# A change to a kernel

A Trainium2 kernel in raw Bass. Each change is traced through the code before it is run; then its result is given, and at the end why.

## The inputs

From the reference program:

~~~python
kernel_name = 'mk_gnn_resnorm_d1_gnn_r8_99b27d'
_drawn_inputs = setup_inputs
def setup_inputs(seed: int=0):
    np.random.seed(seed)
    _w = jnp.asarray
    def _rec_inputs():
        import jax
        import jax.numpy as jnp
        _gk = jax.random.key(seed)
        x = -0.0003713 + 1 * jax.random.normal(jax.random.fold_in(_gk, 1), (6250, 128), jnp.float32)
        _s = jax.random.randint(jax.random.fold_in(_gk, 2), (100000,), 0, 6250, jnp.int32)
        _d = jax.random.randint(jax.random.fold_in(_gk, 3), (100000,), 0, 6250, jnp.int32)
        _loop = jnp.arange(6250, dtype=jnp.int32)
        src = jnp.concatenate([_s, _d, _loop])
        dst = jnp.concatenate([_d, _s, _loop])
        _o = jnp.argsort(dst, stable=True)
        src = src[_o]
        dst = dst[_o]
        edge_attr_128 = 5.93493e-05 + 1.00006 * jax.random.normal(jax.random.fold_in(_gk, 11), (206250, 128), jnp.float32)
        return (x, src, dst, edge_attr_128)
    x, src, dst, edge_attr_128 = _rec_inputs()
    def _L0_gnn_setup():
        import jax, jax.numpy as jnp
        import numpy as np
        N_NODES = 12500
        N_EDGES = 75000
        HIDDEN = 128
        key = jax.random.key(seed)
        ks = jax.random.split(key, 12)
        s = 0.05
        x = jax.random.normal(ks[0], (N_NODES, HIDDEN), dtype=jnp.float32)
        edge_index = jax.random.randint(ks[1], (2, N_EDGES), 0, N_NODES, dtype=jnp.int64)
        edge_features = jax.random.normal(ks[2], (N_EDGES, HIDDEN), dtype=jnp.float32)
        global_feat = jax.random.normal(ks[3], (1, HIDDEN), dtype=jnp.float32)
        W_c = jax.random.normal(ks[4], (3 * HIDDEN, HIDDEN), dtype=jnp.float32) * s
        b_c = jnp.zeros((HIDDEN,), dtype=jnp.float32)
        W1 = jax.random.normal(ks[5], (HIDDEN, HIDDEN), dtype=jnp.float32) * s
        b1 = jnp.zeros((HIDDEN,), dtype=jnp.float32)
        W2 = jax.random.normal(ks[6], (HIDDEN, HIDDEN), dtype=jnp.float32) * s
        b2 = jnp.zeros((HIDDEN,), dtype=jnp.float32)
        W3 = jax.random.normal(ks[7], (HIDDEN, HIDDEN), dtype=jnp.float32) * s
        b3 = jnp.zeros((HIDDEN,), dtype=jnp.float32)
        return {'x': x, 'edge_index': edge_index, 'edge_features': edge_features, 'global_feat': global_feat, 'W_c': W_c, 'b_c': b_c, 'W1': W1, 'b1': b1, 'W2': W2, 'b2': b2, 'W3': W3, 'b3': b3}
    _L0_gnn_all = _L0_gnn_setup()
    _L0_gnn_in = {k: v for k, v in _L0_gnn_all.items() if k in ('global_feat', 'W_c', 'b_c', 'W1', 'b1', 'W2', 'b2', 'W3', 'b3')}
    del _L0_gnn_all
    return {'x': x, 'src': src, 'dst': dst, 'edge_attr_128': edge_attr_128, 'L0_gnn_global_feat': _L0_gnn_in['global_feat'], 'L0_gnn_W_c': _L0_gnn_in['W_c'], 'L0_gnn_b_c': _L0_gnn_in['b_c'], 'L0_gnn_W1': _L0_gnn_in['W1'], 'L0_gnn_b1': _L0_gnn_in['b1'], 'L0_gnn_W2': _L0_gnn_in['W2'], 'L0_gnn_b2': _L0_gnn_in['b2'], 'L0_gnn_W3': _L0_gnn_in['W3'], 'L0_gnn_b3': _L0_gnn_in['b3']}
def setup_inputs(seed=0):
    import zlib
    import numpy as np
    out = dict(_drawn_inputs(seed))
    spreads = {'L0_gnn_b_c': (0.0, 0.8),
     'L0_gnn_b1': (0.0, 0.8),
     'L0_gnn_b2': (0.0, 0.303),
     'L0_gnn_b3': (0.0, 0.1)}
    factors = {}
    for name, (base, spread) in spreads.items():
        noise = np.random.default_rng([zlib.crc32(name.encode()), seed]).standard_normal(out[name].shape)
        drawn = base * np.exp(spread * noise) if base else spread * noise
        out[name] = jnp.asarray(drawn.astype(out[name].dtype))
    for name, factor in factors.items():
        out[name] = (out[name] * factor).astype(out[name].dtype)
    return out
~~~

## The kernel

This version passes the check below. Parts that the changes do not touch are left out, as marked.

~~~python
import concourse.bass as bass
# ... lines 2 to 8 stand in the diff
    P = 128
    N, D = x.shape
    E = src.shape[0]
    TP = 128
    COLS = E // TP
    REST = E - COLS * TP
    TILES = COLS + 1
    ROWS = 3
    TPB = 2
    NBAT = TILES // TPB
    SLOTS = 120
    K = -(-N // P)
    KS = K + 1
    ROWF = D + 1
    BLK = ROWS * ROWF
    CB = 4
# ... lines 25 to 31 stand in the diff
    JB = -(-NBAT // STREAMS) * STREAMS
    TURNS = JB // STREAMS
    HALF = JB // 2
    GAP = ROWS
# ... lines 36 to 43 stand in the diff
    TSHIFT = 9
    assert TROWS == 1 << TSHIFT
    STEPS = -(-((E + K * (STREAMS * GAP + TROWS - 1)) // TROWS) // MS) * MS
    SURE = -(-(E + K * STREAMS * GAP) // TROWS)
    MOST = (E + K * (STREAMS * GAP + TROWS - 1)) // TROWS
    SPARE = 512
    SPT = 4
    SPARES = -(-(MOST - SURE) // SPT)
    END_GAP = GAP - 1 + QR
    FAR = (SPT * SPARES + 1) * TROWS
    JUNK = (MOST + 2) * TROWS + FAR + STREAMS * SPARE
    DROWS = JUNK + TROWS
    UNIT = 3
    RUNITS = ROWF // UNIT
    assert ROWF % UNIT == 0 and SLOTS * ROWS + ROWS <= SPARE and DROWS * RUNITS < 1 << 24 and STEPS <= 512
    NP_ = 125
# ... lines 60 to 69 left out
    with ctx:
        def sb(name, shape, dt=fp32):
            return ctx.enter_context(nc.sbuf_tensor(name, shape, dt))
        def sem(name):
            return ctx.enter_context(nc.semaphore(name))
        ident = sb("ident", [P, P + 1])
        tri = sb("tri", [P, P])
        tri16 = sb("tri16", [P, P], f16)
        ones16 = sb("ones16", [P, P], f16)
        tri_at16 = sb("tri_at16", [P, ODD + P], f16)
        ident2_16 = sb("ident2_16", [P, 2, K], f16)
        keys_k = sb("keys_k", [P, K], f16)
        block_no = sb("block_no", [P, P], f16)
        slot_no = sb("slot_no", [P, ROWS, SLOTS], f16)
        node_no = sb("node_no", [P, P], f16)
        tile_no = sb("tile_no", [P, STEPS], f16)
        part_row = sb("part_row", [P, 1])
        gap_rows = sb("gap_rows", [P, 1])
        far_rows = sb("far_rows", [P, 1])
        back_no = sb("back_no", [P, 1])
# ... lines 90 to 97 stand in the diff
        def carve(words, dt=fp32):
            a = arena[:, at[0]:at[0] + words]
            at[0] += words
            return a if dt == fp32 else a.bitcast(dt)
        ids_i = carve(TILES, i32)
        local1 = carve(TILES)
        key16 = carve(TILES // 2, f16)
        feat = carve(XS * CB * TPB * ROWF).rearrange("p (s t f) -> p s t f", s=XS, f=ROWF)
        perm = carve(4 * TPB * ROWS * SLOTS).rearrange("p (s t n) -> p s t n", s=4, t=TPB)
        rows = carve(STREAMS * BLK).rearrange("p (s n) -> p s n", s=STREAMS)
        border = carve(JB)
# ... lines 109 to 120 stand in the diff
        small = sb("small", [P, 12])
        small_i = sb("small_i", [P, 2], i32)
        small16 = sb("small16", [P, 1], f16)
# ... lines 124 to 128 left out
        spare_at = sb("spare_at", [P, SPARES], i32)
        end_now = sb("end_now", [P, 1], i32)
        spare_now = sb("spare_now", [P, 1], i32)
# ... lines 132 to 139 stand in the diff
        members = sb("members", [P, MS, QR * ROWF])
        mark = sb("mark", [P, 4, QR, P])
        staged = sb("staged", [P, 4, P])
# ... lines 143 to 157 left out
        ones = sb("ones", [1, P])
# ... lines 159 to 169 left out
        mv = sb("mv", [P, 2, CH, 2])
        var = sb("var", [P, 2, CH])
        logv = sb("logv", [P, 2, CH])
# ... lines 173 to 184 stand in the diff
        masks_set = sem("masks_set")
        tables16_set = sem("tables16_set")
        shifted = sem("shifted")
        keys_made = sem("keys_made")
        local_a = sem("local_a")
        local_made = sem("local_made")
        hot_counts_made = sem("hot_counts_made")
        hot_counted = sem("hot_counted")
# ... lines 193 to 199 stand in the diff
        boff1_made = sem("boff1_made")
        gaps_added = sem("gaps_added")
        scanned = sem("scanned")
# ... lines 203 to 205 left out
        base_a = sem("base_a")
# ... lines 207 to 209 left out
        rise_done = sem("rise_done")
        goto_a = sem("goto_a")
        starts_made = sem("starts_made")
        window_done = sem("window_done")
        window_made = sem("window_made")
        gap_at_made = sem("gap_at_made")
        diagonal_made = sem("diagonal_made")
        ends_done = sem("ends_done")
        ends_copied = sem("ends_copied")
        end_a = sem("end_a")
# ... lines 220 to 226 stand in the diff
        ends_zeroed = sem("ends_zeroed")
        spares_zeroed = sem("spares_zeroed")
        feats_loaded = [sem(f"feats_loaded{s}") for s in range(2)]
        rest_loaded = sem("rest_loaded")
        locals_set = sem("locals_set")
        hot_made = sem("hot_made")
        ranked = sem("ranked")
        picked_made = sem("picked_made")
        slot_made = sem("slot_made")
        perm_made = sem("perm_made")
        moved = sem("moved")
# ... lines 238 to 244 stand in the diff
        marked = sem("marked")
        apart_made = sem("apart_made")
        last_marked = sem("last_marked")
# ... lines 248 to 253 left out
        ones_set = sem("ones_set")
# ... lines 255 to 284 left out
        def wait(eng, s, value):
            if not isinstance(value, int) or value > 0:
                eng.wait_ge(s, value)
        def halves(a):
            return [a[:, h * HALF:(h + 1) * HALF] for h in range(2)]
        def chunk_batches(c):
            return min(CB, NBAT - c * CB)
        block = ctx.enter_context(nc.Block())
        @block.sync
        def _(sp):
# ... lines 295 to 304 left out
            sp.wait_ge(zeros_set, 1)
            sp.dma_start(buckets[MOST * TROWS:STEPS * TROWS, :].rearrange("(p r) f -> p (r f)", p=P),
                         zero_src[:, 0:(STEPS - MOST) * QR * ROWF]).then_inc(last_zeroed, 16)
            for s in range(XS, 2 * XS):
                sp.wait_ge(moved, (s + 1 - XS) * CB)
                load(s, s - XS, s // 2)
            with sp.Fori(2, BODIES) as i:
                for s in range(XS):
                    sp.wait_ge(moved, i * BODY + (s + 1 - XS) * CB)
                    load(i * XS + s, s, i * (XS // 2) + s // 2)
            for c in range(BODIES * XS, CHUNKS):
                sp.wait_ge(moved, (c + 1 - XS) * CB)
                if c < CHUNKS - 1:
                    load(c, c % XS, c // 2)
            s, n = c % XS, (NBAT - c * CB) * TPB - 1
            sp.wait_ge(feats_loaded[s % 2], c // 2 * 16)
# ... lines 321 to 327 stand in the diff
                sp.dma_start(members[:, m, :],
                             buckets[bass.ds(s * TROWS, TROWS), :].rearrange("(p r) f -> p (r f)", r=QR))\
                  .then_inc(members_loaded[m], 16)
# ... lines 331 to 335 left out
            with sp.Fori(1, STEPS // MS) as i:
                for m in range(MS):
                    sp.wait_ge(summed, i * MS + (m + 1 - MS))
                    load_members(i * MS + m, m)
            for c, (t0, nt) in enumerate(chunks):
                sp.wait_ge(normed, t0 + nt)
# ... lines 342 to 345 left out
            sp.wait_ge(out_sent, 32 * NCH)
        @block.gpsimd
        def _(pool):
# ... lines 349 to 368 stand in the diff
            pool.affine_select(out=ident[:, :], in_=ident[:, :], compare_op=ALU.not_equal, fill=1.0, base=-1,
                               pattern=[[1, P + 1]], channel_multiplier=-1).then_inc(masks_set, 1)
            pool.affine_select(out=gap_rows[:, :], in_=gap_rows[:, :], compare_op=ALU.not_equal,
# ... lines 372 to 395 stand in the diff
                pool.wait_ge(end_taken, i + 1)
                if not isinstance(i, int):
                    pool.nop(nofuse=True)
                pool.indirect_dma_start(
                    units, bass.IndirectOffsetOnAxis(ap=end_now[:, :], axis=0),
                    zero_src[:, 0:QR * ROWF], None).then_inc(ends_zeroed, 16)
            def spare_tiles(i):
                wait(pool, spares_zeroed, i * 16)
                pool.tensor_copy(spare_now[:, :], spare_at[:, bass.ds(i, 1)]).then_inc(spare_taken, 1)
# ... lines 405 to 407 left out
                pool.indirect_dma_start(
                    units, bass.IndirectOffsetOnAxis(ap=spare_now[:, :], axis=0),
                    zero_src[:, :], None).then_inc(spares_zeroed, 16)
            def scatter(g, c, s, b):
                o = s % 2 * CB + b
# ... lines 413 to 418 stand in the diff
                    units, bass.IndirectOffsetOnAxis(ap=index[0:SLOTS, s, b:b + 1], axis=0),
                    rows[0:SLOTS, o, :], None).then_inc(scattered[o], 16)
# ... lines 421 to 451 left out
            def normalise(c):
                t0, nt = chunks[c]
                pool.wait_ge(shift_ready, c + 1)
                for t in range(nt):
                    part = xn[:, (t0 + t) * D:(t0 + t + 1) * D]
# ... lines 457 to 461 left out
        def _(dve):
# ... lines 463 to 466 left out
            for h in range(2):
# ... lines 468 to 471 left out
                dve.tensor_copy(key16[0:TP, a:b], local1.bitcast(i32)[0:TP, a:b]).then_inc(keys_made, 1)
            def masks():
                dve.wait_ge(masks_set, 4)
                dve.wait_ge(ones_set, 9)
                eye = ident[:, 1:P + 1]
                dve.tensor_copy(tri16[:, :], tri[:, :]).then_inc(tables16_set, 1)
# ... lines 478 to 508 stand in the diff
            dve.wait_ge(gaps_added, 1)
            by_list, incl_by_list = (a[0:KS, :].rearrange("p (c s) -> p s c", s=STREAMS) for a in (count_f, incl_f))
            for o in range(STREAMS):
                wait(dve, scanned, o)
                dve.tensor_tensor_scan(incl_by_list[:, o, :], tmp_f[0:KS, 0:TURNS], by_list[:, o, :],
                                       0.0 if o == 0 else incl_by_list[:, o - 1, TURNS - 1:TURNS],
                                       ALU.mult, ALU.add).then_inc(scanned, 1)
            dve.wait_ge(scanned, STREAMS)
# ... lines 517 to 522 left out
            dve.tensor_copy(small16[0:KS, 0:1], small_i[0:KS, 0:1]).then_inc(tiles_made, 1)
            dve.wait_ge(base_done, 1)
            dve.tensor_copy(small[0:KS, 0:1], ps[0:KS, SMALL, 0:1]).then_inc(base_a, 1)
# ... lines 526 to 530 left out
            dve.tensor_scalar(gap_at[0:K, :], incl_f[0:K, JB - STREAMS:JB], small[0:K, 2:3], float(RUNITS),
                              ALU.add, ALU.mult).then_inc(gap_at_made, 1)
            dve.wait_ge(base_made, 2)
            dve.scalar_tensor_tensor(tmp_f[0:KS, :], incl_f[0:KS, :], small[0:KS, 1:2], count_f[0:KS, :],
                                     ALU.add, ALU.subtract).then_inc(places_a, 1)
            dve.tensor_copy(small[0:KS, 5:6], small_i[0:KS, 0:1]).then_inc(base_a, 1)
            dve.wait_ge(base_a, 2)
            dve.tensor_tensor(small[0:KS, 3:4], small[0:KS, 0:1], small[0:KS, 5:6], ALU.add).then_inc(base_a, 1)
            dve.tensor_tensor(small[0:KS, 4:5], small[0:KS, 2:3], incl_f[0:KS, JB - 1:JB], ALU.add).then_inc(base_a, 1)
            dve.wait_ge(base_a, 4)
            eye = ident[0:KS, 1:KS + 1]
            dve.tensor_scalar(diagonal[0:KS, 0, :], eye, small[0:KS, 3:4], float(TROWS), ALU.mult, ALU.mult)\
               .then_inc(diagonal_made, 1)
            dve.tensor_scalar(diagonal[0:KS, 1, :], eye, small[0:KS, 4:5], None, ALU.mult).then_inc(diagonal_made, 1)
# ... lines 545 to 571 stand in the diff
                dve.wait_ge(end_a, 1)
                dve.scalar_tensor_tensor(end_f[:, 1, :], tile_ends[:, 1, :], float(GAP - 1), end_f[:, 0, :],
                                         ALU.add, ALU.is_le).then_inc(end_b, 1)
                dve.tensor_scalar(spare_at[:, :], spare_no[:, :], tile_ends[:, 0, K - 1:K], float(RUNITS), ALU.add, ALU.mult)\
                   .then_inc(end_at_made, 1)
                dve.tensor_scalar(end_f[:, 0, :], end_f[:, 0, :], junk_no[:, :], None, ALU.subtract).then_inc(end_a, 1)
                dve.wait_ge(end_a, 2)
                dve.wait_ge(end_b, 1)
                dve.tensor_tensor(end_f[:, 0, :], end_f[:, 0, :], end_f[:, 1, :], ALU.mult).then_inc(end_c, 1)
# ... lines 581 to 593 stand in the diff
                wait(dve, slot_made, c)
                dve.tensor_tensor(picked[0:TP, 0:n, :],
                                  hotc[0:TP, s % 2, :, :, :].rearrange("p b t k -> p (b t) k")[:, 0:n, :],
# ... lines 597 to 599 left out
                wait(dve, perm_made, (c - 1) * (CB * TPB))
                dve.tensor_reduce(slot_f[0:TP, s % 2, 0:n], picked[0:TP, 0:n, :], AX.X, ALU.add).then_inc(slot_made, 1)
            def permutation(g, b, c, s):
                wait(dve, moved, g - 3)
                if b == 0:
                    dve.wait_ge(slot_made, c + 1)
                for t in range(TPB):
# ... lines 607 to 640 stand in the diff
                if b == 2 and (not last or c + 1 < CHUNKS):
# ... lines 642 to 661 stand in the diff
            dve.tensor_tensor(x3, x3, b3all[0:NP_, :].unsqueeze(1).to_broadcast([NP_, NT, D]), ALU.add)\
               .then_inc(xb_ready, 1)
            def mark_nodes(s, m, turn):
                dve.wait_ge(members_loaded[m], turn * 16 + 16)
                wait(dve, summed, s - 3)
                for r in range(QR - 1):
                    last = dve.tensor_scalar(mark[:, m % 4, r, :], node_no[:, :],
                                             members[:, m, r * ROWF + D:(r + 1) * ROWF], None, ALU.is_equal)
                last.then_inc(marked, 1)
# ... lines 671 to 675 left out
            def softplus(layer, c):
                n = chunks[c][1] * NP_
                dve.wait_ge(log_done[layer], c + 1)
                dve.scalar_tensor_tensor(act_h[:, layer, c % 2, 0:n], act_z[:, layer, c % 2, 0:n], 0.0,
                                         act_a[:, layer, c % 2, 0:n], ALU.max, ALU.add).then_inc(hidden[layer], 1)
            def residual(c):
                t0, nt = chunks[c]
                part = xn[:, t0 * D:(t0 + nt) * D]
# ... lines 684 to 699 left out
            def rstd(c):
# ... lines 701 to 713 left out
                dve.tensor_tensor(r, sq, r0, ALU.mult).then_inc(rstd_ready, 1)
# ... lines 715 to 723 left out
        def _(act):
# ... lines 725 to 729 left out
                act.dma_start(c_sb[:, :], v.rearrange("(k a) -> k a", a=1)).then_inc(weights_loaded, 16)
            act.dma_start(b3row[:, :], b3.rearrange("(a k) -> a k", a=1)).then_inc(weights_loaded, 16)
# ... lines 732 to 746 stand in the diff
            def set_locals(c, s):
                wait(act, moved, (c + 1 - XS) * CB)
                n = (CB if not isinstance(c, int) else chunk_batches(c)) * TPB
                if not isinstance(c, int):
                    act.nop(nofuse=True)
                act.activation(feat[0:TP, s, 0:n, D], local1[0:TP, bass.ds(c * (CB * TPB), n)], ACT.Copy)\
                   .then_inc(locals_set, 1)
# ... lines 754 to 768 stand in the diff
                        take(i * BODY + (s * CB + b), b, i * XS + s, s, i * (XS // 2) + s // 2)
            take_body(0)
# ... lines 771 to 775 left out
            act.activation(wcT[:, :, :], ps[:, 4, 0:2 * D], ACT.Copy).then_inc(turned_w_copied, 1)
            act.wait_ge(const_c_done, 1)
            act.activation(const_c[:, :], ps[:, 6, 0:1], ACT.Identity, bias=col_bc[:, :]).then_inc(const_c_ready, 1)
            act.wait_ge(b3_spread, 1)
            act.activation(b3all[:, :], ps[:, 7, 0:D], ACT.Copy).then_inc(b3_ready, 1)
            act.wait_ge(folded, 1)
            act.activation(wxa[:, :, :], ps[:, 5, 2 * D:4 * D], ACT.Copy).then_inc(folded_ready, 1)
            act.wait_ge(const_1_done, 1)
            act.activation(const_1[:, :], ps[:, 6, 1:2], ACT.Identity, bias=col_b1[:, :]).then_inc(const_1_ready, 1)
            act.wait_ge(const_1_ready, 1)
            def log1p_exp(layer, c):
# ... lines 787 to 791 left out
                bias = (const_1, col_b2)[layer]
# ... lines 793 to 810 left out
            def last_apart(s, m, turn):
                act.wait_ge(members_loaded[m], turn * 16 + 16)
                wait(act, last_marked, s - 1)
                act.activation(apart[:, m % 2, :], node_no[:, :], ACT.Abs, scale=-1.0,
                               bias=members[:, m, QR * ROWF - 1:QR * ROWF]).then_inc(apart_made, 1)
# ... lines 816 to 820 left out
            def act_step(s, m, turn):
                ends = isinstance(s, int)
# ... lines 823 to 847 left out
        def _(pe):
            pe.wait_ge(bucket_set, 2)
            for k in range(K):
                pe.wait_ge(hot_counts_made, k + 1)
                for h in range(2):
                    n = (HALF, NBAT - HALF)[h]
                    for t in range(TPB):
                        mm = pe.matmul(ps[0:K, CNT + h, 0:n], to_bucket[0:TP, K - 1 - k:2 * K - 1 - k],
                                       of_bucket[0:TP, k % 3, h * HALF * TPB:(h * HALF + n) * TPB]
# ... lines 857 to 871 stand in the diff
            pe.matmul(ps[0:KS, SMALL, 0:1], tri16[0:KS, 0:KS], small16[0:KS, 0:1], start=True, stop=True)\
# ... lines 873 to 887 stand in the diff
                pe.wait_ge(hot_made, c + 1)
                wait(pe, slot_made, c - 1)
                out_ = ps[0:TP, RANK + s % 2, 0:n].rearrange("p (b t k) -> p b t k", b=nb, t=TPB)
# ... lines 891 to 896 left out
                for b in range(0, nb, 2):
                    mm = pe.matmul(out_[:, b:b + 2, :, :], pair16[:, bass.ds(c * (CB // 2) + b // 2, 1)].to_broadcast([P, TP]),
                                   ident2_16[:, :, :].unsqueeze(2).to_broadcast([P, 2, TPB, K]), start=False,
                                   stop=(b + 2 == nb))
                mm.then_inc(ranked, 1)
            def move(g, b, c, s, turn, at):
                if b == 0:
                    pe.wait_ge(feats_loaded[s % 2], turn * 16 + 16)
# ... lines 905 to 907 left out
                wait(pe, rows_ready, g - 3)
                pe.wait_ge(perm_made, g * TPB + TPB)
                for r in range(ROWS):
                    for t in range(TPB):
                        mm = pe.matmul(ps[0:SLOTS, MOVED + b, r * ROWF:(r + 1) * ROWF],
                                       perm[0:TP, b, t, r * SLOTS:(r + 1) * SLOTS],
# ... lines 914 to 942 stand in the diff
                        for b in range(CB):
                            work(i * BODY + j * (2 * CB) + (s * CB + b), b, i * XS + j * 2 + s, s,
                                 i * (XS // 2) + j, j * 2 + s)
# ... lines 946 to 948 left out
            pe.wait_ge(index_ready, CHUNKS)
            pe.wait_ge(slot_made, CHUNKS)
            eye = ident[:, 1:P + 1]
            pe.wait_ge(weights_loaded, 16 * 9)
            for part in range(2):
                mm = pe.matmul(ps[:, 4, part * D:(part + 1) * D], wc[:, part, :], eye, start=True, stop=True)
            mm.then_inc(turned_w, 1)
            pe.matmul(ps[:, 6, 0:1], wc[:, 2, :], col_glob[:, :], start=True, stop=True).then_inc(const_c_done, 1)
            pe.matmul(ps[:, 7, 0:D], ones[:, :], b3row[:, :], start=True, stop=True).then_inc(b3_spread, 1)
            pe.wait_ge(turned_w_copied, 1)
            for part in range(2):
                mm = pe.matmul(ps[:, 5, (2 + part) * D:(3 + part) * D], wcT[:, part, :], w1[:, :],
# ... lines 961 to 967 left out
            def sum_members(s, m):
# ... lines 969 to 971 left out
                for r in range(QR):
                    mm = pe.matmul(ps[:, m, 0:P], members[:, m, r * ROWF:r * ROWF + D], mark[:, m % 4, r, :],
# ... lines 974 to 996 left out
            def linear3(c):
                pe.wait_ge(hidden[1], c + 1)
                wait(pe, resid_done, c - 1)
                for t in range(chunks[c][1]):
                    mm = pe.matmul(ps[0:NP_, LIN3 + c % 2, t * D:(t + 1) * D],
# ... lines 1002 to 1030 left out
~~~

## The check

Each version is built for the chip and then run in the instruction-level simulator with its race detector on. The run must end, and the outputs must be finite and agree with the reference within bounds. A version can fail by a data race, a semaphore race, a deadlock, NaN or inf, wrong values, a read of memory that it has not written, or a refusal by the build. The simulator fills memory that was never written with NaN and refuses most reads of bytes that still belong to an earlier tile.

## Change 1, to the kernel above

~~~diff
--- before.py
+++ after.py
@@ -2,7 +2,7 @@
 from concourse import mybir
 from contextlib import ExitStack
 def gnn_bucketed_edge_sum_mlp_layernorm(nc, x, xT, src, feats, glob, W_c, b_c, W1, b1, W2, b2, W3, b3, out):
-    fp32, f16, bf16, i32 = mybir.dt.float32, mybir.dt.float16, mybir.dt.bfloat16, mybir.dt.int32
+    fp32, f16, i32 = mybir.dt.float32, mybir.dt.float16, mybir.dt.int32
     ALU = mybir.AluOpType
     ACT = mybir.ActivationFunctionType
     AX = mybir.AxisListType
@@ -25,7 +25,7 @@
     XS = 4
     BODY = CB * XS
     RS = 8
-    RC = 2
+    AHEAD = RS + 3
     BODIES = (NBAT - 1) // BODY
     CHUNKS = -(-NBAT // CB)
     STREAMS = 2 * CB
@@ -36,8 +36,7 @@
     ODD = 64
     assert NBAT * TPB == TILES and NBAT - HALF <= HALF <= 512
     assert (TP * TPB + K * (ROWS - 1)) // ROWS <= SLOTS <= P and ROWS * ROWF <= 512
-    THIRD = {2: 256, 3: 171}[ROWS]
-    assert all((n + ROWS - 1) * THIRD >> 9 == -(-n // ROWS) for n in range(TP * TPB + 1))
+    assert ROWS == 3
     MS = 8
     QR = 4
     TROWS = QR * P
@@ -90,8 +89,10 @@
         junk_no = sb("junk_no", [P, 1])
         spare_no = sb("spare_no", [P, SPARES])
         ones32 = sb("ones32", [P, P])
-        differ = sb("differ", [P, KS])
-        arena_words = max(2 * TILES + TILES // 2 + XS * CB * TPB * ROWF + 4 * TPB * ROWS * SLOTS + STREAMS * BLK + 6 * JB + STEPS,
+        differ = sb("differ", [P, P])
+        before16 = sb("before16", [P, P], f16)
+        zero_col = sb("zero_col", [P, 1])
+        arena_words = max(2 * TILES + TILES // 2 + XS * CB * TPB * ROWF + 4 * TPB * ROWS * SLOTS + STREAMS * BLK + 5 * JB + STEPS,
                           N + 3 * 4 * 4 * NP_)
         arena = sb("arena", [P, arena_words + 64])
         at = [0]
@@ -109,12 +110,11 @@
         count_f = carve(JB)
         incl_f = carve(JB)
         tmp_f = carve(JB)
-        tmp_i = carve(JB, i32)
         whole16 = carve(JB // 2, f16)
         pair16 = carve(HALF // 2, f16)
         starts16 = carve(-(-STEPS // 2), f16)[:, 0:STEPS]
         assert at[0] <= arena_words + 64
-        goto3 = sb("goto3", [P, JB, 3], bf16)
+        goto16 = sb("goto16", [P, JB], f16)
         hotc = sb("hotc", [P, 2, CB, TPB, K], f16)
         of_bucket = sb("of_bucket", [P, 3, TILES], f16)
         to_bucket = sb("to_bucket", [P, 2 * K - 1], f16)
@@ -132,8 +132,7 @@
         window = sb("window", [1, STEPS], i32)
         slot_f = sb("slot_f", [P, 2, CB * TPB])
         picked = sb("picked", [P, CB * TPB, K])
-        reach = sb("reach", [P, RC, CB, P], bf16)
-        index_f = sb("index_f", [P, 2, CB])
+        reach = sb("reach", [P, RS, P], f16)
         index = sb("index", [P, XS, CB], i32)
         sums = sb("sums", [P, KS * P])
         zero_src = sums[:, 0:SPT * QR * ROWF]
@@ -173,12 +172,13 @@
         guess = sb("guess", [P, 2, CH])
         newt = sb("newt", [P, 2, 3, CH])
         ps = ctx.enter_context(nc.psum_tensor("ps", [P, 8, 512], fp32))
-        CNT, BOFF, RISE, SMALL, WINDOW = 0, 2, 4, 6, 7
+        CNT, BOFF, RISE, SMALL, PAIRS, WINDOW = 0, 2, 0, 6, 7, 3
         MOVED, RANK, GOTO = 0, 4, 6
         LIN1, LIN2, LIN3 = 2, 4, 6
         ids_loaded = sem("ids_loaded")
         pads_set = sem("pads_set")
         iota_set = sem("iota_set")
+        zero_made = sem("zero_made")
         zeros_set = sem("zeros_set")
         consts_set = sem("consts_set")
         bucket_set = sem("bucket_set")
@@ -193,7 +193,6 @@
         counts_a = sem("counts_a")
         counts_b = sem("counts_b")
         thirds_a = sem("thirds_a")
-        thirds_b = sem("thirds_b")
         whole_made = sem("whole_made")
         boff_done = sem("boff_done")
         border_made = sem("border_made")
@@ -220,7 +219,6 @@
         end_b = sem("end_b")
         end_c = sem("end_c")
         end_at_made = sem("end_at_made")
-        gaps_zeroed = sem("gaps_zeroed")
         last_zeroed = sem("last_zeroed")
         end_taken = sem("end_taken")
         spare_taken = sem("spare_taken")
@@ -238,7 +236,6 @@
         rows_ready = sem("rows_ready")
         reach_made = sem("reach_made")
         reach_used = sem("reach_used")
-        index_a = sem("index_a")
         index_ready = sem("index_ready")
         scattered = [sem(f"scattered{o}") for o in range(STREAMS)]
         members_loaded = [sem(f"members_loaded{s}") for s in range(MS)]
@@ -321,7 +318,7 @@
             sp.dma_start(feat[0:REST, s, n, 0:D], feats[COLS * TP:E, :]).then_inc(rest_loaded, 16)
             sp.dma_start(feat[0:TP, s, 0:n, 0:D], feats_v[:, COLS - n:COLS, :]).then_inc(feats_loaded[s % 2], 16)
             for o in range(STREAMS):
-                sp.wait_ge(scattered[o], (NBAT - o + STREAMS - 1) // STREAMS * 16)
+                sp.wait_ge(scattered[o], (NBAT - o + STREAMS - 1) // STREAMS * 16 + 16)
             sp.wait_ge(ends_zeroed, 16 * BODIES)
             sp.wait_ge(spares_zeroed, 16 * SPARES)
             def load_members(s, m):
@@ -349,20 +346,11 @@
             pool.iota(ids_i[:, COLS:TILES], [[0, 1]], base=K * P, channel_multiplier=0).then_inc(pads_set, 1)
             pool.iota(keys_k[:, :], [[1, K]], base=0, channel_multiplier=0,
                       allow_small_or_imprecise_dtypes=True).then_inc(iota_set, 1)
-            pool.memset(sums[:, :], 0.0).then_inc(zeros_set, 1)
-            pool.memset(ones16[:, :], 1.0).then_inc(ones_set, 1)
-            pool.memset(ones[:, :], 1.0).then_inc(ones_set, 1)
-            pool.memset(ones32[:, :], 1.0).then_inc(ones_set, 1)
-            pool.memset(goto3[:, :, :], 0.0).then_inc(ones_set, 1)
-            pool.memset(count_f[:, :], 0.0).then_inc(ones_set, 1)
-            pool.memset(tmp_f[:, :], 1.0).then_inc(ones_set, 1)
-            pool.memset(border[:, :], 0.0).then_inc(ones_set, 1)
-            pool.memset(tri_at16[:, :], 0.0).then_inc(ones_set, 1)
-            pool.memset(ident2_16[:, :, :], 0.0).then_inc(ones_set, 1)
+            pool.memset(zero_col[:, :], 0.0).then_inc(zero_made, 1)
             pool.memset(tri[:, :], 1.0).then_inc(consts_set, 1)
             pool.memset(ident[:, :], 0.0).then_inc(consts_set, 1)
             pool.memset(gap_rows[:, :], float(GAP)).then_inc(consts_set, 1)
-            pool.memset(far_rows[:, :], 0.0).then_inc(consts_set, 1)
+            pool.memset(far_rows[:, :], -0.5 * ROWS).then_inc(consts_set, 1)
             pool.wait_ge(consts_set, 4)
             pool.affine_select(out=tri[:, :], in_=tri[:, :], compare_op=ALU.is_gt, fill=0.0, base=0,
                                pattern=[[1, P]], channel_multiplier=-1).then_inc(masks_set, 1)
@@ -372,24 +360,32 @@
                                fill=float(SPARE), base=-K, pattern=[[0, 1]], channel_multiplier=1)\
                 .then_inc(masks_set, 1)
             pool.affine_select(out=far_rows[:, :], in_=far_rows[:, :], compare_op=ALU.not_equal,
-                               fill=float(FAR), base=-K, pattern=[[0, 1]], channel_multiplier=1)\
+                               fill=FAR - 0.5 * ROWS, base=-K, pattern=[[0, 1]], channel_multiplier=1)\
                 .then_inc(masks_set, 1)
             for t, pattern, base, mult in (
                     (block_no[:, :], [[1, P]], 0, 0), (slot_no[:, :, :], [[1, ROWS], [ROWS, SLOTS]], 1, 0),
                     (node_no[:, :], [[1, P]], 1, 0), (tile_no[:, :], [[1, STEPS]], 0, 0),
-                    (part_row[:, :], [[0, 1]], 0, ROWS), (back_no[:, :], [[0, 1]], -QR, -QR),
+                    (part_row[:, :], [[0, 1]], 0, ROWS * RUNITS), (back_no[:, :], [[0, 1]], -QR, -QR),
                     (junk_no[:, :], [[0, 1]], JUNK, QR),
                     (spare_no[:, :], [[SPT * TROWS, SPARES]], 0, SPT * QR)):
                 pool.iota(t, pattern, base=base, channel_multiplier=mult,
                           allow_small_or_imprecise_dtypes=True).then_inc(iota_set, 1)
+            pool.memset(ones16[:, :], 1.0).then_inc(ones_set, 1)
+            pool.memset(ones[:, :], 1.0).then_inc(ones_set, 1)
+            pool.memset(ones32[:, :], 1.0).then_inc(ones_set, 1)
+            pool.memset(before16[:, :], 0.0).then_inc(ones_set, 1)
+            pool.memset(count_f[:, :], 0.0).then_inc(ones_set, 1)
+            pool.memset(tmp_f[:, :], 1.0).then_inc(ones_set, 1)
+            pool.memset(differ[:, :], 0.0).then_inc(ones_set, 1)
+            pool.memset(tri_at16[:, :], 0.0).then_inc(ones_set, 1)
+            pool.memset(ident2_16[:, :, :], 0.0).then_inc(ones_set, 1)
             pool.wait_ge(zeros_set, 1)
             pool.wait_ge(gap_at_made, 1)
             for o in range(STREAMS):
                 pool.indirect_dma_start(
                     units, bass.IndirectOffsetOnAxis(ap=gap_at[0:K, o:o + 1], axis=0),
-                    zero_src[0:K, 0:(GAP if o < STREAMS - 1 else END_GAP) * ROWF], None).then_inc(gaps_zeroed, 16)
+                    zero_src[0:K, 0:(GAP if o < STREAMS - 1 else END_GAP) * ROWF], None).then_inc(scattered[o], 16)
             pool.wait_ge(last_zeroed, 16)
-            pool.wait_ge(gaps_zeroed, 16 * STREAMS)
             def end_of_bucket(i):
                 wait(pool, ends_zeroed, i * 16)
                 pool.tensor_copy(end_now[:, :], end_at[:, bass.ds(i, 1)]).then_inc(end_taken, 1)
@@ -413,6 +409,8 @@
                 if b == 0:
                     pool.wait_ge(index_ready, c + 1)
                 pool.wait_ge(rows_ready, g + 1)
+                if isinstance(g, int) and g < STREAMS:
+                    pool.wait_ge(scattered[o], 16)
                 if not isinstance(g, int):
                     pool.nop(nofuse=True)
                 pool.indirect_dma_start(
@@ -478,31 +476,47 @@
                 dve.tensor_copy(tri_at16[:, ODD:ODD + KS], tri[:, 0:KS]).then_inc(tables16_set, 1)
                 dve.tensor_copy(ident2_16[0:K, 0, :], eye[0:K, 0:K]).then_inc(tables16_set, 1)
                 dve.tensor_copy(ident2_16[ODD:ODD + K, 1, :], eye[ODD:ODD + K, ODD:ODD + K]).then_inc(tables16_set, 1)
-                dve.tensor_tensor(differ[:, :], eye[:, 0:KS], ident[:, 0:KS], ALU.subtract).then_inc(tables16_set, 1)
+                for at_ in (0, ODD):
+                    dve.tensor_copy(before16[:, at_:at_ + KS], tri[:, 0:KS]).then_inc(tables16_set, 1)
+                    dve.memset(before16[:, at_ + KS:at_ + KS + 1], float(P)).then_inc(tables16_set, 1)
+                    dve.tensor_tensor(differ[:, at_:at_ + KS + 1], eye[:, 0:KS + 1], ident[:, 0:KS + 1], ALU.subtract)\
+                       .then_inc(tables16_set, 1)
             def mark_bucket(k):
                 wait(dve, hot_counted, k - 2)
                 dve.tensor_scalar(of_bucket[0:TP, k % 3, :], key16[0:TP, :], float(k), None, ALU.is_equal)\
                    .then_inc(hot_counts_made, 1)
+            def hot(c, s):
+                n = TPB * (CB if not isinstance(c, int) else chunk_batches(c))
+                wait(dve, slot_made, c - 1)
+                dve.tensor_tensor(hotc[0:TP, s % 2, :, :, :].rearrange("p b t k -> p (b t) k")[:, 0:n, :],
+                                  keys_k[0:TP, :].unsqueeze(1).to_broadcast([TP, n, K]),
+                                  key16[0:TP, bass.ds(c * (CB * TPB), n)].unsqueeze(2).to_broadcast([TP, n, K]),
+                                  ALU.is_equal).then_inc(hot_made, 1)
             dve.wait_ge(keys_made, 2)
             for k in range(K):
                 mark_bucket(k)
-                if k == 3:
+                if k == K // 3:
                     masks()
-            dve.tensor_scalar(local1[0:TP, :], key16[0:TP, :], float(-P), 1.0, ALU.mult, ALU.add).then_inc(local_a, 1)
-            dve.wait_ge(local_a, 1)
-            dve.tensor_tensor(local1[0:TP, :], local1[0:TP, :], ids_i[0:TP, :], ALU.add).then_inc(local_a, 1)
+                if k == K // 2:
+                    dve.tensor_scalar(local1[0:TP, :], key16[0:TP, :], float(-P), 1.0, ALU.mult, ALU.add).then_inc(local_a, 1)
+                if k == K // 2 + 6:
+                    dve.wait_ge(local_a, 1)
+                    dve.tensor_tensor(local1[0:TP, :], local1[0:TP, :], ids_i[0:TP, :], ALU.add).then_inc(local_a, 1)
+                if k == K // 2 + 14:
+                    dve.wait_ge(iota_set, 1)
+                    hot(0, 0)
+                if k == K // 2 + 18:
+                    hot(1, 1)
             dve.wait_ge(hot_counted, K)
             dve.wait_ge(iota_set, 1)
             dve.wait_ge(ones_set, 9)
             dve.tensor_copy(count_f[0:K, 0:HALF], ps[0:K, CNT, 0:HALF]).then_inc(counts_a, 1)
             dve.wait_ge(counts_a, 1)
             dve.wait_ge(counts_b, 1)
-            dve.tensor_scalar(tmp_i[0:K, :], count_f[0:K, :], float(ROWS - 1), float(THIRD), ALU.add, ALU.mult)\
+            dve.tensor_scalar(whole16[0:K, :], count_f[0:K, :], 1.0 / ROWS, 1024.0 + 1.0 / ROWS, ALU.mult, ALU.add)\
                .then_inc(thirds_a, 1)
             dve.wait_ge(thirds_a, 1)
-            dve.tensor_single_scalar(tmp_i[0:K, :], tmp_i[0:K, :], 9, ALU.logical_shift_right).then_inc(thirds_b, 1)
-            dve.wait_ge(thirds_b, 1)
-            dve.tensor_copy(whole16[0:K, :], tmp_i[0:K, :]).then_inc(whole_made, 1)
+            dve.tensor_scalar(whole16[0:K, :], whole16[0:K, :], -1024.0, None, ALU.add).then_inc(whole_made, 1)
             dve.wait_ge(masks_set, 4)
             ends = count_f[0:KS, JB - STREAMS:JB]
             dve.tensor_scalar(ends, ends, gap_rows[0:KS, :], None, ALU.add).then_inc(gaps_added, 1)
@@ -545,27 +559,15 @@
             dve.wait_ge(iota_set, 9)
             dve.wait_ge(places_a, 1)
             dve.wait_ge(border_made, 2)
-            dve.scalar_tensor_tensor(count_f[0:KS, :], border[0:KS, :], float(-ROWS), tmp_f[0:KS, :],
+            dve.scalar_tensor_tensor(count_f[0:KS, :], border[0:KS, :], float(ROWS), tmp_f[0:KS, :],
                                      ALU.mult, ALU.add).then_inc(places_made, 1)
-            dve.wait_ge(base_a, 1)
-            dve.tensor_scalar(starts16[0:KS, :], tile_no[0:KS, :], small[0:KS, 0:1], None, ALU.is_ge)\
-               .then_inc(starts_made, 1)
-            for h in range(2):
-                rise = ps[0:KS, RISE + h, 0:HALF]
-                rest = halves(tmp_f)[h][0:KS, :]
-                hi, mid, lo = (goto3[0:KS, h * HALF:(h + 1) * HALF, j] for j in range(3))
+            for h, part in enumerate(halves(goto16)):
+                rise = ps[:, RISE + h, 0:HALF]
                 dve.wait_ge(rise_done, h + 1)
-                dve.tensor_copy(hi, rise).then_inc(goto_a, 1)
-                dve.wait_ge(goto_a, 4 * h + 1)
-                dve.tensor_tensor(rest, rise, hi, ALU.subtract).then_inc(goto_a, 1)
-                dve.wait_ge(goto_a, 4 * h + 2)
-                dve.tensor_copy(mid, rest).then_inc(goto_a, 1)
-                dve.wait_ge(goto_a, 4 * h + 3)
-                dve.tensor_tensor(lo, rest, mid, ALU.subtract).then_inc(goto_a, 1)
-            dve.wait_ge(goto_a, 8)
-            dve.wait_ge(window_done, 1)
-            dve.tensor_scalar(window[:, :], ps[0:1, WINDOW, 0:STEPS], -1.0, float(P), ALU.add, ALU.mult)\
-               .then_inc(window_made, 1)
+                dve.tensor_scalar(part, rise, 0.125, None, ALU.mult).then_inc(goto_a, 1)
+                dve.wait_ge(goto_a, 2 * h + 1)
+                dve.scalar_tensor_tensor(part[ODD:P, :], rise[ODD:P, :], 0.125, part[ODD:P, :], ALU.mult, ALU.subtract)\
+                   .then_inc(goto_a, 1)
             def ends_of_buckets():
                 dve.wait_ge(ends_copied, 1)
                 dve.tensor_scalar(end_f[:, 0, :], tile_ends[:, 0, :], back_no[:, :], None, ALU.add).then_inc(end_a, 1)
@@ -581,13 +583,6 @@
                 dve.wait_ge(end_c, 1)
                 dve.tensor_scalar(end_at[:, :], end_f[:, 0, :], junk_no[:, :], float(RUNITS), ALU.add, ALU.mult)\
                    .then_inc(end_at_made, 1)
-            def hot(c, s):
-                n = TPB * (CB if not isinstance(c, int) else chunk_batches(c))
-                wait(dve, slot_made, c - 1)
-                dve.tensor_tensor(hotc[0:TP, s % 2, :, :, :].rearrange("p b t k -> p (b t) k")[:, 0:n, :],
-                                  keys_k[0:TP, :].unsqueeze(1).to_broadcast([TP, n, K]),
-                                  key16[0:TP, bass.ds(c * (CB * TPB), n)].unsqueeze(2).to_broadcast([TP, n, K]),
-                                  ALU.is_equal).then_inc(hot_made, 1)
             def slots(c, s):
                 n = TPB * (CB if not isinstance(c, int) else chunk_batches(c))
                 dve.wait_ge(ranked, c + 1)
@@ -607,34 +602,13 @@
                     dve.tensor_scalar(perm[0:TP, b, t, :], slot_no[0:TP, :, :].rearrange("p r b -> p (r b)"),
                                       slot_f[0:TP, s % 2, b * TPB + t:b * TPB + t + 1], None, ALU.is_equal)\
                        .then_inc(perm_made, 1)
-            def reached(c, r):
-                wait(dve, reach_used, (c + 1 - RC) * CB)
-                dve.tensor_tensor(reach[:, r, :, 0:SLOTS], block_no[:, 0:SLOTS].unsqueeze(1).to_broadcast([P, CB, SLOTS]),
-                                  border[:, bass.ds(c * CB, CB)].unsqueeze(2).to_broadcast([P, CB, SLOTS]),
-                                  ALU.is_ge).then_inc(reach_made, 1)
-            def indices(c, s, turn):
-                n = CB if not isinstance(c, int) else chunk_batches(c)
-                dve.wait_ge(reach_used, c * CB + n)
-                dve.tensor_reduce(index_f[0:SLOTS, s % 2, 0:n],
-                                  ps[0:SLOTS, GOTO + s % 2, 0:n * 3].rearrange("p (b j) -> p b j", j=3),
-                                  AX.X, ALU.add).then_inc(index_a, 1)
-                for b in range(CB):
-                    wait(dve, scattered[s % 2 * CB + b], (turn - 1) * 16)
-                dve.wait_ge(index_a, c + 1)
-                dve.tensor_scalar(index[0:SLOTS, s, 0:n], index_f[0:SLOTS, s % 2, 0:n], part_row[0:SLOTS, :], float(RUNITS),
-                                  ALU.add, ALU.mult)\
-                   .then_inc(index_ready, 1)
-            dve.wait_ge(border_made, 2)
-            hot(0, 0)
-            hot(1, 1)
-            for c in range(2):
-                reached(c, c)
-            indices(0, 0, 0)
-            reached(2, 0)
             slots(0, 0)
             permutation(0, 0, 0, 0)
             permutation(1, 1, 0, 0)
-            def place(g, b, c, s, turn):
+            dve.wait_ge(base_a, 1)
+            dve.tensor_scalar(starts16[0:KS, :], tile_no[0:KS, :], small[0:KS, 0:1], None, ALU.is_ge)\
+               .then_inc(starts_made, 1)
+            def place(g, b, c, s):
                 last = isinstance(g, int)
                 if b == 0 and (not last or c + 2 < CHUNKS):
                     hot(c + 2, (s + 2) % XS)
@@ -642,20 +616,21 @@
                     slots(c + 1, (s + 1) % XS)
                 if not last or g + 2 < NBAT:
                     permutation(g + 2, (b + 2) % CB, c + (b + 2) // CB, (s + (b + 2) // CB) % XS)
-                if b == 1 and (not last or c + 3 < CHUNKS):
-                    reached(c + 3, (s + 3) % RC)
-                if b == CB - 1 and (not last or c + 1 < CHUNKS):
-                    indices(c + 1, (s + 1) % XS, turn + (s % 2 + 1) // 2)
             def place_body(i):
                 for s in range(XS):
                     for b in range(CB):
-                        place(i * BODY + (s * CB + b), b, i * XS + s, s, i * (XS // 2) + s // 2)
-            place_body(0)
+                        place(i * BODY + (s * CB + b), b, i * XS + s, s)
+            for g in range(BODY):
+                place(g, g % CB, g // CB, g // CB)
+                if g == 1:
+                    dve.wait_ge(window_done, 1)
+                    dve.tensor_scalar(window[:, :], ps[0:1, WINDOW, 0:STEPS], -1.0, float(P), ALU.add, ALU.mult)\
+                       .then_inc(window_made, 1)
             ends_of_buckets()
             with dve.Fori(1, BODIES - 1) as i:
                 place_body(i)
             for g in range((BODIES - 1) * BODY, NBAT):
-                place(g, g % CB, g // CB, g // CB % XS, g // STREAMS)
+                place(g, g % CB, g // CB, g // CB % XS)
             dve.wait_ge(x_loaded, 32)
             dve.wait_ge(b3_ready, 1)
             x3 = xn[:, :].rearrange("p (t f) -> p t f", f=D)
@@ -732,15 +707,35 @@
             xn_v = xn[:, :].rearrange("p (t f) -> p t f", f=D)
             for a, b in ((0, 112), (112, NP_)):
                 act.dma_start(xn_v[a:b, :, :], x_v[a:b, :, :]).then_inc(x_loaded, 16)
+            act.wait_ge(zero_made, 1)
+            act.activation(sums[:, :], zero_col[:, :].to_broadcast([P, KS * P]), ACT.Copy).then_inc(zeros_set, 1)
             act.wait_ge(hot_counted, K)
             act.wait_ge(ones_set, 9)
             act.activation(count_f[0:K, HALF:NBAT], ps[0:K, CNT + 1, 0:NBAT - HALF], ACT.Copy).then_inc(counts_b, 1)
             for h, part in enumerate(halves(border)):
                 act.wait_ge(boff_done, h + 1)
-                act.activation(part[0:KS, :], ps[0:KS, BOFF + h, 0:HALF], ACT.Copy).then_inc(border_made, 1)
+                act.activation(part[:, :], ps[:, BOFF + h, 0:HALF], ACT.Copy, scale=-1.0, bias=0.5).then_inc(border_made, 1)
             act.wait_ge(boff_done, 3)
-            act.activation(pair16[:, :], ps[:, WINDOW, 0:HALF], ACT.Identity, scale=float(ROWS), bias=1.0)\
+            act.activation(pair16[:, :], ps[:, PAIRS, 0:HALF], ACT.Identity, scale=float(ROWS), bias=1.0)\
                .then_inc(boff1_made, 1)
+            def reached(g, r):
+                wait(act, reach_used, g + 1 - RS)
+                if not isinstance(g, int):
+                    act.nop(nofuse=True)
+                act.activation(reach[:, r, 0:SLOTS], block_no[:, 0:SLOTS], ACT.Sign, bias=border[:, bass.ds(g, 1)])\
+                   .then_inc(reach_made, 1)
+            def indices(c, s, turn):
+                n = CB if not isinstance(c, int) else chunk_batches(c)
+                act.wait_ge(reach_used, c * CB + n)
+                if not isinstance(c, int) or c >= XS:
+                    for b in range(CB):
+                        act.wait_ge(scattered[s % 2 * CB + b], turn * 16)
+                act.activation(index[0:SLOTS, s, 0:n], ps[0:SLOTS, GOTO + s % 2, 0:n], ACT.Identity,
+                               scale=4.0 * RUNITS, bias=part_row[0:SLOTS, :]).then_inc(index_ready, 1)
+            act.wait_ge(border_made, 2)
+            act.wait_ge(iota_set, 9)
+            for g in range(RS):
+                reached(g, g % RS)
             act.wait_ge(ends_done, 1)
             act.activation(tile_ends[:, :, :].rearrange("p a k -> p (a k)"), ps[:, SMALL, 8:8 + 2 * KS], ACT.Copy)\
                .then_inc(ends_copied, 1)
@@ -754,15 +749,24 @@
             def take_rows(g, b, s, turn):
                 o = s % 2 * CB + b
                 act.wait_ge(moved, g + 1)
-                wait(act, scattered[o], turn * 16)
+                if not isinstance(turn, int) or turn:
+                    act.wait_ge(scattered[o], turn * 16 + 16)
                 act.activation(rows[0:SLOTS, o, :], ps[0:SLOTS, MOVED + b, 0:BLK], ACT.Copy).then_inc(rows_ready, 1)
             act.wait_ge(local_a, 2)
             for c in range(XS - 1):
                 set_locals(c, c)
+            for g in range(RS, AHEAD):
+                reached(g, g % RS)
+            indices(0, 0, 0)
             def take(g, b, c, s, turn):
-                if b == 0 and (not isinstance(c, int) or c + XS - 1 < CHUNKS):
+                ends = isinstance(g, int)
+                if b == 0 and (not ends or c + XS - 1 < CHUNKS):
                     set_locals(c + (XS - 1), (s + XS - 1) % XS)
+                if b == 1 and (not ends or c + 1 < CHUNKS):
+                    indices(c + 1, (s + 1) % XS, turn + (s % 2 + 1) // 2)
                 take_rows(g, b, s, turn)
+                if not ends or g + AHEAD < NBAT:
+                    reached(g + AHEAD, (s * CB + b + AHEAD) % RS)
             def take_body(i):
                 for s in range(XS):
                     for b in range(CB):
@@ -857,15 +861,15 @@
                                        .rearrange("p (j t) -> p j t", t=TPB)[:, :, t],
                                        start=(k == 0 and t == 0), stop=(k == K - 1 and t == TPB - 1))
                 mm.then_inc(hot_counted, 1)
-            pe.wait_ge(tables16_set, 5)
+            pe.wait_ge(tables16_set, 10)
             pe.wait_ge(ones_set, 9)
             pe.wait_ge(whole_made, 1)
             for h, part in enumerate(halves(whole16)):
-                pe.matmul(ps[0:KS, BOFF + h, 0:HALF], tri16[0:K, 0:KS], part[0:K, :], start=True, stop=True)\
+                pe.matmul(ps[:, BOFF + h, 0:HALF], before16[0:K, :], part[0:K, :], start=True, stop=True)\
                   .then_inc(boff_done, 1)
             for odd in range(2):
                 at_ = (1 - odd) * ODD
-                mm = pe.matmul(ps[:, WINDOW, 0:HALF], tri_at16[0:K, at_:at_ + P],
+                mm = pe.matmul(ps[:, PAIRS, 0:HALF], tri_at16[0:K, at_:at_ + P],
                                whole16[0:K, :].rearrange("p (j a) -> p j a", a=2)[:, :, odd], start=(odd == 0), stop=(odd == 1))
             mm.then_inc(boff_done, 1)
             pe.wait_ge(tiles_made, 1)
@@ -873,15 +877,11 @@
               .then_inc(base_done, 1)
             pe.wait_ge(places_made, 1)
             for h, part in enumerate(halves(count_f)):
-                pe.matmul(ps[0:KS, RISE + h, 0:HALF], differ[0:KS, :], part[0:KS, :], start=True, stop=True)\
+                pe.matmul(ps[:, RISE + h, 0:HALF], differ[0:KS, :], part[0:KS, :], start=True, stop=True)\
                   .then_inc(rise_done, 1)
             pe.wait_ge(diagonal_made, 2)
             pe.matmul(ps[:, SMALL, 8:8 + 2 * KS], ones32[0:KS, :], diagonal[0:KS, :, :].rearrange("p a k -> p (a k)"),
                       start=True, stop=True).then_inc(ends_done, 1)
-            pe.wait_ge(starts_made, 1)
-            pe.wait_ge(boff1_made, 1)
-            pe.matmul(ps[0:1, WINDOW, 0:STEPS], ones16[0:KS, 0:1], starts16[0:KS, :], start=True, stop=True)\
-              .then_inc(window_done, 1)
             def rank(c, s):
                 nb = CB if not isinstance(c, int) else chunk_batches(c)
                 n = nb * TPB * K
@@ -914,29 +914,36 @@
                                        feat[0:TP, bass.ds(at, 1), b * TPB + t, :].rearrange("p s f -> p (s f)"),
                                        start=(t == 0), stop=(t == TPB - 1))
                 mm.then_inc(moved, 1)
-            def goto(g, b, c, s):
+            def goto(g, b, c, s, r):
                 if b == 0:
-                    wait(pe, index_a, c - 1)
-                pe.wait_ge(reach_made, c + 1)
-                pe.matmul(ps[0:SLOTS, GOTO + s % 2, b * 3:(b + 1) * 3], reach[:, s % RC, b, 0:SLOTS],
-                          goto3[:, bass.ds(g, 1), :].rearrange("p g j -> p (g j)"), start=True, stop=True)\
+                    wait(pe, index_ready, c - 1)
+                pe.wait_ge(reach_made, g + 1)
+                pe.matmul(ps[0:SLOTS, GOTO + s % 2, b:b + 1], reach[:, r, 0:SLOTS],
+                          goto16[:, bass.ds(g, 1)], start=True, stop=True)\
                   .then_inc(reach_used, 1)
-            pe.wait_ge(goto_a, 8)
             pe.wait_ge(boff1_made, 1)
             pe.wait_ge(ends_copied, 1)
             rank(0, 0)
             rank(1, 1)
+            pe.wait_ge(goto_a, 4)
             for g in range(RS):
-                goto(g, g % CB, g // CB, g // CB)
+                goto(g, g % CB, g // CB, g // CB, g)
             def work(g, b, c, s, turn, at):
                 last = isinstance(g, int)
                 if b == 1 and (not last or c + 2 < CHUNKS):
                     rank(c + 2, s)
                 move(g, b, c, s, turn, at)
                 if not last or g + RS < NBAT:
-                    goto(g + RS, b, c + RS // CB, s)
+                    goto(g + RS, b, c + RS // CB, s, s * CB + b)
             for g in range(BODY):
+                if g == 3:
+                    pe.wait_ge(window_made, 1)
                 work(g, g % CB, g // CB, g // CB % 2, g // CB // 2, g // CB)
+                if g == 0:
+                    pe.wait_ge(starts_made, 1)
+                    pe.wait_ge(border_made, 2)
+                    pe.matmul(ps[0:1, WINDOW, 0:STEPS], ones16[0:KS, 0:1], starts16[0:KS, :], start=True, stop=True)\
+                      .then_inc(window_done, 1)
             with pe.Fori(1, BODIES - 1) as i:
                 with pe.Fori(0, XS // 2) as j:
                     for s in range(2):
~~~

### Trace

1. Hunks in order.
   - Names: bf16 and RC go, AHEAD = 11 arrives, ROWS is asserted 3.
   - Buffers: differ becomes [P,P]; before16 and zero_col are new; tmp_i goes; goto3 becomes goto16; reach becomes [P,8,P] f16; index_f goes.
   - PSUM: RISE 4→0, WINDOW 7→3, PAIRS = 7.
   - Semaphores: zero_made is new; thirds_b, gaps_zeroed and index_a go. Gap DMAs now increment scattered[o].
   - Pool: memsets reordered; far_rows shifted by -1.5; part_row scaled by RUNITS; per-stream gap wait in scatter.
   - DVE: new rounding, hot(0)/hot(1) and local1 moved up, goto16 made, window later.
   - ACT: zeroes sums, flips border, takes over reached and indices.
   - PE: goto per batch, window matmul moved after work(0).

2. Constants: E=206250, TILES=1612, NBAT=806, K=49, KS=50, JB=808, HALF=404, CHUNKS=202, BODIES=50, RUNITS=43. Space: goto falls from 4848 to 1616 bytes, reach stays 2048, the arena loses one JB, small tables grow by under 1 KiB. The carves after `rows` need 4·808+404+202+STEPS/2 words, inside the 5·JB + STEPS budget.

3. Rounding. n/3 + 1024 + 1/3 written as f16 lies in [1024, 2048), where spacing is 1. n=3q gives q+1/3→q; 3q+1 gives q+2/3→q+1; 3q+2 gives q+1. That is ceil(n/3). VectorE computes in fp32 inside, so the cast rounds once. `wait_ge(thirds_a, 1)` separates the in-place subtraction.

4. Index algebra. tri[p,j]=1 for p<j, so BOFF row j is the block offset, row 50 is 128·total, repeated at 64..114, zero elsewhere. differ gives rise_j = V_j - V_(j-1), with rise_50 = -V_49. Sign(block + 0.5 - boff) is +1 up to bucket k and -1 after; row 50 exceeds any block below 120. The sum is 2V_k. With 0.125 it is V_k/4, and `scale=4.0 * RUNITS` restores V_k·43; part_row adds 129p. Unused rows have rise 0, and border there is 0.5, so no NaN enters.

5. Does the 0.5 leak? `count_f = border*ROWS + tmp_f` gains 1.5, and far_rows holds -1.5 (FAR-1.5 at row 49). The lines applying far_rows are left out; a gap_at fed from the same column would be off, but gap_at uses `small[0:K, 2:3]` while tmp_f uses `small[..., 1:2]`, which fits far_rows entering column 1 only.

6. Precision. |V| is near 260k with FAR=25088; /8 is about 32k, below f16's limit. The high part keeps 11 bits; rows 64+ hold the residual, a small multiple of 1/8, exact. Products by ±1 sum in fp32. Index values stay below 2^24 by the assert.

7. Operand rules. `scalar_tensor_tensor(part[ODD:P], rise..., part...)` has one PSUM input, f16 output in SBUF, all starting at partition 64. ACT Copy with scale -1 and bias 0.5 is an affine ACTIVATE; the Trainium skill's ScalarE page gives bias and scale as immediates or [P,1] pointers. reached's bias has a loop-held offset; the skill does not say anything against it.

8. Startup counts. ones_set: nine memsets, nine awaited. tables16_set: 4 + 2·3 = 10. iota_set: 1+8 = 9, awaited by ACT before block_no and part_row. hot at k=38 and 42 waits iota_set 1 and follows keys_made 2. local1 at k=24 and 30 has its local_a wait. zero_col precedes sums through zero_made.

9. Banks. Rise enters banks 0 and 1 after counts_a and counts_b, via places_made. move(0) writes bank 0 after goto_a 4. Window writes bank 3 after border_made 2, so ACT's BOFF read is over; move(3) waits window_made. Bank 7 pairs are read before boff1_made, awaited before goto; bank 6 ends before ends_copied. No collision.

10. Could the window order deadlock? DVE emits starts_made after permutation(1); PE work(0) needs perm_made 2 and goto(8) needs reach_made 9 and index_ready 1. ACT's reached(8..10) need reach_used 1..3, and indices(0) needs 4; PE's eight first gotos supply them. DVE waits window_done after place(1), which PE reaches after work(0). PE at g=3 waits for that. The chain closes.

11. Steady state, g=400. PE goto(408), chunk 102, waits index_ready 101, the last reader of that bank, and reach_made 409. ACT makes reached(408) after take(397), needing moved 398. indices(100) runs in take(397) and needs reach_used 404, reached by work(395). reached(411) needs reach_used 404 for slot 411%8=3. Slots agree: goto uses g%8. Last: chunk 201 has n=2, and g+11<806 stops reached at 805.

12. scattered counts. After turn t the value is 16+16(t+1). take_rows at turn t needs 16t+16, which turn t-1 gives. indices for chunk c reuses chunk c-4, turn c//2-2, giving 16·(c//2): the awaited value (chunk 4: 32). SP's end value has +16. Could a gap and a scatter both satisfy a wait? `if isinstance(g, int) and g < STREAMS: pool.wait_ge(scattered[o], 16)` orders them, provided Pool's first body uses integers; that call is left out.

13. Removing the all-gaps wait. Stream o's gap is three rows, met only by spill of stream o. The last gap is END_GAP=6 rows. If it starts at data end (relative n+21), it reaches n+27, while the bucket is rounded up from n+24. With slack under 3 rows it touches the next bucket's first rows, which g=0 of stream 0 may write after waiting only scattered[0]. Whether any of 49 bucket sizes leaves so little slack cannot be counted here; roughly one chance in four. In time the gap DMA is issued long before rows_ready 1, so values should survive, though DMA order on one queue is not guaranteed. End-of-bucket zeroes overlap the gap too, but need DVE's place(15), so moved past 8, so rows already scattered; Pool has then passed all eight gap waits.

14. Late reuse: PE still waits index_ready 202 before banks 4 to 7, which now also implies ACT's last border and reach use.

15. Weighing: every printed count, bank and slot closes. The riskiest new access is the stream-7 gap against early scatters, closed per stream by `pool.wait_ge(scattered[o], 16)` but not across buckets; that is data-dependent. The forecast is a pass, with a DRAM race as the remaining danger.

Verdict before the run: it passes the check (chance of passing: 77 in 100).

### Result

The version passed the check.

## Why change 1 passed

A near version failed with a data race:

~~~text
PsumBankConflict: PSUM bank conflict (core 0): PE WRITE(ps) and the earlier DVE READ(ps) both use PSUM bank 4, partitions 0-31, and nothing orders them: the earlier instruction is DVE instruction #96 and engine PE is only synchronized with DVE instructions through #95.
Prior Instruction I-1370 : DVE TensorScalarPtr wait:S[rise_done]>=1 out=[dt.float16@goto16_set:[[808, 128], [1, 404]]] in=[dt.float32@ps_set+2048:[[4096, 128], [1, 404]], 0.125] op0=AluOpType.mult reverse0=False op1=AluOpType.bypass reverse1=False apply_transpose=False is_tensor_scalar_addr=False is_scalar_tensor_tensor=False is_tensor_tensor_scan=False negate_second_output=False  update:S[goto_a]++1
[cut]
~~~

From that version to this one:

~~~diff
--- before.py
+++ after.py
@@ -173,5 +173,5 @@
         newt = sb("newt", [P, 2, 3, CH])
         ps = ctx.enter_context(nc.psum_tensor("ps", [P, 8, 512], fp32))
-        CNT, BOFF, RISE, SMALL, PAIRS, WINDOW = 0, 2, 4, 6, 7, 3
+        CNT, BOFF, RISE, SMALL, PAIRS, WINDOW = 0, 2, 0, 6, 7, 3
         MOVED, RANK, GOTO = 0, 4, 6
         LIN1, LIN2, LIN3 = 2, 4, 6
~~~

The easiest place to break is where PE runs ahead of DVE's reads of rise. PE issues `rank(0, 0)` and `rank(1, 1)` after waiting `boff1_made` and `ends_copied`, and only then `pe.wait_ge(goto_a, 4)`. Rank writes `ps[0:TP, RANK + s % 2, 0:n]`, banks 4 and 5, with no wait for goto16.

This version puts RISE at 0, so rise lies in banks 0 and 1. Their next PE writer is `move`, at `MOVED + b`, behind `goto_a` 4. Their earlier use, the counts, is over: `whole_made` follows DVE's waits on `counts_a` and `counts_b`, and PE waits `whole_made` before the rise matmuls.

The near version differs only in RISE = 4. Its message names DVE #96, `wait:S[rise_done]>=1`, reading `ps_set+2048`, which is 4 × 512 words: bank 4. PE was synchronized only through #95, which fits the preceding DVE instruction, the one that signals `places_made`. The PE instruction is cut; rank(0, 0) is likely, being the printed bank 4 write before the `goto_a` wait.

The message states the conflict. The Trainium skill's PSUM page adds that TensorE writing and VectorE reading one bank and quadrant at once raises an error on trn2.

The trace in hindsight. Step 9 decided it: rise in banks 0 and 1, with move(0) behind `goto_a` 4. It never set rank's banks 4 and 5 against rise, the hazard that the near version shows.

Step 13 overreaches with "so moved past 8, so rows already scattered". place(15) waits for moved 14; move(13) waits for rows_ready 10, which shows `scattered[0]` and `scattered[1]` at 32 and says nothing of streams 2 to 7.

Steps 5, 12 and 13 leaned on left-out lines: the use of far_rows, Pool's first body and its order. The pass settles the values and the absence of a reported race for these inputs. Whether the six-row last gap can meet the next bucket's first rows for other inputs, or on the chip, was not run.

To carry over. When a PSUM region moves to other banks, find the next writer of each new bank in PE's program order, and check that a wait for the last reader stands before that writer, not merely before the consumer of the copied data.
